# A change to a kernel

A Trainium2 kernel in Tile for eight cores. Each change is traced through the code before it is run; then its result is given, and at the end why.

## The inputs

From the reference program:

~~~python
kernel_name = 'mk_seq_preln_d1_jaxref_r8_961147'
_drawn_inputs = setup_float32
def setup_float32(seed: int=0):
    np.random.seed(seed)
    _w = jnp.asarray
    def _L0_attn_setup():
        import jax, jax.numpy as jnp
        import numpy as np
        import math
        B, S, DM = (1, 256, 512)
        H, HKV, HD = (32, 8, 128)
        EPS = 1e-06
        NEG_INF = -1e+30
        def _alibi_slopes(n_heads: int) -> np.ndarray:
            start = 2 ** (-2 ** (-(math.log2(n_heads) - 3)))
            return np.array([start * start ** i for i in range(n_heads)], dtype=np.float32)
        def _rmsnorm(t, w):
            tf = t.astype(jnp.float32)
            inv = jax.lax.rsqrt(jnp.mean(tf * tf, axis=-1, keepdims=True) + EPS)
            return (tf * inv * w).astype(t.dtype)
        key = jax.random.key(0)
        ks = jax.random.split(key, 5)
        std = 0.02
        return {'x': jax.random.normal(ks[0], (B, S, DM), dtype=jnp.float32), 'Wq': jax.random.normal(ks[1], (H * HD, DM), dtype=jnp.float32) * std, 'Wk': jax.random.normal(ks[2], (HKV * HD, DM), dtype=jnp.float32) * std, 'Wv': jax.random.normal(ks[3], (HKV * HD, DM), dtype=jnp.float32) * std, 'Wo': jax.random.normal(ks[4], (H * HD, DM), dtype=jnp.float32).T * (std / math.sqrt(2 * 32)), 'q_norm_w': jnp.ones((HD,), dtype=jnp.float32), 'k_norm_w': jnp.ones((HD,), dtype=jnp.float32)}
    _L0_attn_in = _L0_attn_setup()
    def _L0_ffn_setup():
        import jax, jax.numpy as jnp
        import numpy as np
        ALPHA = 32
        R = 16
        SCALING = ALPHA / R
        key = jax.random.key(0)
        k1, k2, k3, k4 = jax.random.split(key, 4)
        B_, S, D = (4, 256, 512)
        H, r, O = (8, R, 512)
        x = jax.random.normal(k1, (B_, S, D), dtype=jnp.float32)
        A = jax.random.normal(k2, (H, r, D), dtype=jnp.float32) * 0.02
        Bm = jax.random.normal(k3, (H, O, r), dtype=jnp.float32) * 0.02
        Wr = jax.random.normal(k4, (H, D), dtype=jnp.float32) * 0.02
        br = jnp.zeros((H,), dtype=jnp.float32)
        return {'x': x, 'A': A, 'B': Bm, 'Wr': Wr, 'br': br}
    _L0_ffn_in = _L0_ffn_setup()
    _d = {'L0_attn_x': _L0_attn_in['x'], 'L0_attn_Wq': _L0_attn_in['Wq'], 'L0_attn_Wk': _L0_attn_in['Wk'], 'L0_attn_Wv': _L0_attn_in['Wv'], 'L0_attn_Wo': _L0_attn_in['Wo'], 'L0_attn_q_norm_w': _L0_attn_in['q_norm_w'], 'L0_attn_k_norm_w': _L0_attn_in['k_norm_w'], 'L0_ffn_A': _L0_ffn_in['A'], 'L0_ffn_B': _L0_ffn_in['B'], 'L0_ffn_Wr': _L0_ffn_in['Wr'], 'L0_ffn_br': _L0_ffn_in['br']}
    _x0 = _d['L0_attn_x']
    _d['L0_attn_x'] = jax.random.normal(jax.random.fold_in(jax.random.key(0), 1), (2, 1024, 512), dtype=_x0.dtype)
    del _x0
    return _d
def setup_float32(seed=0):
    import zlib
    import numpy as np
    out = dict(_drawn_inputs(seed))
    spreads = {'L0_attn_q_norm_w': (1.0, 0.6), 'L0_attn_k_norm_w': (1.0, 0.6), 'L0_ffn_br': (0.0, 0.1)}
    factors = {'L0_attn_Wq': 3.269, 'L0_attn_Wk': 3.268}
    for name, (base, spread) in spreads.items():
        noise = np.random.default_rng([zlib.crc32(name.encode()), seed]).standard_normal(out[name].shape)
        drawn = base * np.exp(spread * noise) if base else spread * noise
        out[name] = jnp.asarray(drawn.astype(out[name].dtype))
    for name, factor in factors.items():
        out[name] = (out[name] * factor).astype(out[name].dtype)
    return out
def setup_inputs():
    return {k: jnp.asarray(v).astype(jnp.bfloat16) for k, v in setup_float32(0).items()}
~~~

## The kernel

This version passes the check below.

~~~python
import math
import numpy as np
from concourse import mybir
import concourse.bass as bass
from concourse.kernels.custom_comms.mesh import (
    tile_mesh_allgather_device,
    tile_mesh_reducescatter_device,
)
A = mybir.AluOpType
ET = mybir.EngineType
F = mybir.ActivationFunctionType
AX = mybir.AxisListType
BF = mybir.dt.bfloat16
F32 = mybir.dt.float32
GROUPS = [list(range(8))]
ALL = ("core_a", "core_b", "hbm")
B, S, D, HD, NH = 2, 1024, 512, 128, 4
CSHIFT = 8.0
NBINS = 44
PIECES = [(0, 0, 8), (1, 5, 3), (1, 2, 3), (1, 0, 2)]
FFN = [[0], [1], [3, 2]]
ROW = {0: 0, 1: 0, 3: 0, 2: 16 * PIECES[3][2]}
ROWS = [sum(16 * PIECES[k][2] for k in ks) for ks in FFN]
OF = {k: g for g, ks in enumerate(FFN) for k in ks}
UNITS = [(0, [h]) for h in range(NH)]
UNITS += [(1, [0, 1]), (1, [2, 3]), (2, [0, 1]), (2, [2, 3]), (3, [0, 1, 2, 3])]
TH = 13
def input_shard_spec():
    return {
        "L0_attn_Wq": (ALL, None),
        "L0_attn_Wk": (ALL, None),
        "L0_attn_Wv": (ALL, None),
        "L0_attn_Wo": (None, ALL),
    }
def _slopes():
    start = 2 ** (-2 ** (-(math.log2(32) - 3)))
    return np.array([start * start**i for i in range(32)], dtype=np.float32)
def merge(*streams):
    items = []
    for k, (st, lo, hi) in enumerate(streams):
        for i, f in enumerate(st):
            items.append((lo + (hi - lo) * (i + 0.5) / len(st), k, i, f))
    for _, _, _, f in sorted(items, key=lambda t: t[:3]):
        f()
def kernel(tc, ins, outs):
    nc = tc.nc
    x, out = ins["L0_attn_x"], outs[0]
    V, SC, PE, GP = nc.vector, nc.scalar, nc.tensor, nc.gpsimd
    negsl = np.ascontiguousarray(
        np.broadcast_to(-_slopes().reshape(8, 1, NH), (8, 128, NH)).astype(np.float32)
    )
    sl_dram = nc.inline_tensor(negsl, name="neg_slopes")
    id_dram = nc.inline_tensor(np.eye(128, dtype=np.float32), name="ident_f32")
    with (
        tc.sbuf_pool(name="const", bufs=1) as cp,
        tc.sbuf_pool(name="big", bufs=1) as big,
        tc.psum_pool(name="ps", bufs=1) as pp,
        tc.sbuf_pool(name="wk", bufs=2) as wk,
        tc.sbuf_pool(name="fin", bufs=2) as fin,
    ):
        xT = big.tile([128, 4, 2048], BF, name="xT")
        wT = big.tile([128, 4, 768], BF, name="wT")
        wTc = big.tile([128, 4, 768], BF, name="wTc")
        woT = big.tile([128, NH, D], BF, name="woT")
        qkT = [big.tile([128, 5, S], BF, name=f"qkT{b}") for b in range(B)]
        vext = [big.tile([128, 8, 130], BF, name=f"vext{b}") for b in range(B)]
        aT = [big.tile([128, NH, S], BF, name=f"aT{b}") for b in range(B)]
        dec = [big.tile([128, S], BF, name=f"dec{h}") for h in range(NH)]
        def one(shape, dt, name):
            return pp.tile(shape, dt, name=name, tag="one", bufs=4)
        SC.preload_act_table_set("natural_log_exp_and_others")
        xf = x[:, :, :].rearrange("b s d -> (b s) d")
        def load_x(t):
            nc.sync.dma_start_transpose(
                out=xT[:, :, t * 256 : (t + 1) * 256], in_=xf[t * 256 : (t + 1) * 256, :]
            )
        nc.sync.dma_start_transpose(out=wT[:, :, 0:512], in_=ins["L0_attn_Wq"][:, :])
        load_x(0)
        nc.sync.dma_start_transpose(out=wT[:, :, 512:640], in_=ins["L0_attn_Wk"][:, :])
        nc.sync.dma_start_transpose(out=wT[:, :, 640:768], in_=ins["L0_attn_Wv"][:, :])
        for t in range(1, 8):
            load_x(t)
        delta = cp.tile([128, S], F32, name="delta")
        GP.iota(delta[:], pattern=[[1, S]], base=0, channel_multiplier=-1, allow_small_or_imprecise_dtypes=True)
        GP.tensor_scalar_max(out=delta[:, 0:128], in0=delta[:, 0:128], scalar1=0.0)
        pid = nc.gpsimd.partition_id()
        pid_sp = nc.sync.partition_id()
        nsl = cp.tile([128, NH], F32, name="nsl")
        GP.dma_start(out=nsl[:], in_=sl_dram[bass.ds(pid, 1), :, :].rearrange("o p h -> (o p) h"))
        ident_f = cp.tile([128, 128], F32, name="ident_f")
        nsl_e = cp.tile([128, NH], F32, name="nsl_e")
        V.tensor_scalar(out=nsl_e[:], in0=nsl[:], scalar1=128e-6 / math.sqrt(128.0), scalar2=None, op0=A.mult)
        SC.dma_start(out=ident_f[:], in_=id_dram[:, :])
        wqk = cp.tile([128, 2, 128], BF, name="wqk")
        SC.dma_start(out=wqk[:, 0, :], in_=ins["L0_attn_q_norm_w"][:].unsqueeze(0).to_broadcast([128, 128]))
        SC.dma_start(out=wqk[:, 1, :], in_=ins["L0_attn_k_norm_w"][:].unsqueeze(0).to_broadcast([128, 128]))
        ident = cp.tile([128, 128], BF, name="ident")
        V.tensor_copy(ident[:], ident_f[:])
        meanm = cp.tile([128, 128], BF, name="meanm")
        V.memset(meanm[:], 1.0 / 512)
        ones = cp.tile([128, 1], BF, name="ones")
        V.memset(ones[:], 1.0 / 512)
        wq_w = cp.tile([128, 128], BF, name="wq_w")
        V.tensor_tensor(out=wq_w[:], in0=wqk[:, 0, :], in1=wqk[:, 1, :], op=A.mult)
        for b in range(B):
            GP.memset(vext[b][:, :, 128:130], 1.0)
        eps5 = cp.tile([128, 1], F32, name="eps5")
        V.memset(eps5[:], 1e-5)
        cbias = cp.tile([128, 1], F32, name="cbias")
        V.memset(cbias[:], CSHIFT)
        def decay(h):
            SC.activation(dec[h][:], delta[:], F.Exp, bias=cbias[:], scale=nsl[:, h : h + 1])
            GP.affine_select(
                out=dec[h][:, 0:128], in_=dec[h][:, 0:128], pattern=[[1, 128]],
                compare_op=A.is_ge, fill=0.0, base=0, channel_multiplier=-1,
            )
        awT = cp.tile([128, 4, 136], BF, name="awT")
        bT = cp.tile([128, D], BF, name="bT")
        xoT = [cp.tile([128, 4, M], BF, name=f"xoT{g}") for g, M in enumerate(ROWS)]
        vare = cp.tile([128, 16], F32, name="vare")
        rstd = cp.tile([128, 16], F32, name="rstd")
        EXS = math.sqrt(128.0) / 128e-6
        NT = 64 + NBINS + 1
        chk = cp.tile([128, NT], F32, name="chk")
        rls, acc = chk[:, 0:64], chk[:, 64 : 64 + NBINS]
        V.memset(acc, 1.0)
        lim = cp.tile([128, NT], F32, name="lim")
        V.memset(lim[:, 0:64], math.exp(10.0 - CSHIFT))
        V.memset(lim[:, 64 : 64 + NBINS], math.exp(62.0 + CSHIFT))
        V.memset(lim[:, 64 + NBINS : NT], math.exp(13.0))
        ones_f = cp.tile([128, 128], F32, name="ones_f")
        V.memset(ones_f[:], 1.0)
        bin_no = [0]
        def center(lo, hi):
            mp = one([128, 512], F32, "mean_ps")
            for c in range(4):
                PE.matmul(mp[:, 0 : hi - lo], lhsT=meanm[:], rhs=wT[:, c, lo:hi], start=c == 0, stop=c == 3)
            mb = wk.tile([128, 512], BF, name="mb")
            SC.activation(mb[:, 0 : hi - lo], mp[:, 0 : hi - lo], F.Copy)
            for c in range(4):
                V.tensor_tensor(out=wTc[:, c, lo:hi], in0=wT[:, c, lo:hi], in1=mb[:, 0 : hi - lo], op=A.subtract)
        def warm(n):
            wp = one([128, 128], F32, "warm_ps")
            for _ in range(n):
                PE.matmul(wp[:], lhsT=meanm[:], rhs=meanm[:], start=True, stop=True)
        xsq = {}
        def squares(eng, lo, hi, cs=range(4)):
            if lo not in xsq:
                xsq[lo] = wk.tile([128, 4, (hi - lo) * 128], BF, name="xsq", bufs=3)
            c0, c1 = cs[0], cs[-1] + 1
            xg = xT[:, c0:c1, lo * 128 : hi * 128]
            if eng is SC:
                SC.activation(xsq[lo][:, c0:c1, :], xg, F.Square)
            else:
                eng.tensor_tensor(out=xsq[lo][:, c0:c1, :], in0=xg, in1=xg, op=A.mult)
        def stats_mm(lo, hi, st):
            n = hi - lo
            for t in range(n):
                tok = slice((lo + t) * 128, (lo + t + 1) * 128)
                for c in range(4):
                    PE.matmul(st[:, t : t + 1], lhsT=xT[:, c, tok], rhs=ones[:], start=c == 0, stop=c == 3)
                for c in range(4):
                    PE.matmul(
                        st[:, n + t : n + t + 1], lhsT=xsq[lo][:, c, t * 128 : (t + 1) * 128], rhs=ones[:], start=c == 0, stop=c == 3
                    )
        def stats_post(lo, hi, st):
            n = hi - lo
            m2 = wk.tile([128, 4], F32, name="m2")
            SC.activation(m2[:, 0:n], st[:, 0:n], F.Square)
            V.scalar_tensor_tensor(out=vare[:, lo:hi], in0=st[:, n : 2 * n], scalar=1e-5, in1=m2[:, 0:n], op0=A.add, op1=A.subtract)
        def stats_fin(lo, hi):
            n = hi - lo
            lnv = wk.tile([128, 4], F32, name="lnv")
            SC.activation(lnv[:, 0:n], vare[:, lo:hi], F.Ln)
            SC.activation(rstd[:, lo:hi], lnv[:, 0:n], F.Exp, scale=-0.5)
        def qkv_ps(T):
            if T % 2 == 0 and T < TH:
                ps = pp.tile([128, S], F32, name="qkv_ps", tag="sp", bufs=2)
                return ps[:, 0:512], ps[:, 512:768], ps[:, 0:640], ps[:, 768:800]
            return one([128, 512], F32, "pq")[:], one([128, 256], F32, "pk")[:], None, None
        def qkv_mm(T, ps, lo, hi):
            for c in range(4):
                PE.matmul(ps, lhsT=xT[:, c, T * 128 : (T + 1) * 128], rhs=wTc[:, c, lo:hi], start=c == 0, stop=c == 3)
        def qkv(T):
            ps = qkv_ps(T)
            qkv_mm(T, ps[0], 0, 512)
            qkv_mm(T, ps[1], 512, 768)
            return ps
        tiles = {}
        us = {}
        def qkv_evac(T):
            pq, pk, pqk, _ = tiles[T]
            u = us[T] = wk.tile([128, 640], BF, name="u", bufs=5)
            if pqk is not None:
                SC.activation(u[:], pqk, F.Copy)
            else:
                SC.activation(u[:, 0:512], pq, F.Copy)
                SC.activation(u[:, 512:640], pk[:, 0:128], F.Copy)
        def qkv_square(T):
            sq = wk.tile([128, 5, 128], BF, name="sq", bufs=3)
            uh = us[T][:].rearrange("p (h d) -> p h d", h=5)
            GP.tensor_tensor(out=sq[:, 0:2], in0=uh[:, 0:2], in1=uh[:, 0:2], op=A.mult)
            V.tensor_tensor(out=sq[:, 2:5], in0=uh[:, 2:5], in1=uh[:, 2:5], op=A.mult)
            return sq
        def qkv_v(T):
            SC.activation(vext[T // 8][:, T % 8, 0:128], tiles[T][1][:, 128:256], F.Copy, scale=rstd[:, T : T + 1])
        def qkv_sum(sq):
            sh = wk.tile([128, 5, 64], BF, name="sh", bufs=3)
            V.tensor_tensor(out=sh[:], in0=sq[:, :, 0:64], in1=sq[:, :, 64:128], op=A.add)
            ss = wk.tile([128, 5], F32, name="ss", bufs=3)
            V.tensor_reduce(out=ss[:], in_=sh[:], axis=AX.X, op=A.add)
            return ss
        rr = {}
        def qkv_r(T, ss):
            r = wk.tile([128, 5], F32, name="r", bufs=3)
            SC.activation(r[:], ss[:], F.Ln, bias=vare[:, T : T + 1], scale=1.0 / 128e-6)
            SC.activation(r[:], r[:], F.Exp, scale=-0.5)
            rr[T] = r
        def qkv_norm(T):
            b, bt = T // 8, T % 8
            u, r = us[T], rr[T]
            qkn = u
            uq, uk = u[:, 0:512].rearrange("p (h d) -> p h d", h=4), u[:, 512:640]
            GP.tensor_tensor(out=uk, in0=uk, in1=r[:, 4:5].to_broadcast([128, 128]), op=A.mult)
            V.tensor_tensor(out=uq, in0=uq, in1=r[:, 0:4].unsqueeze(2).to_broadcast([128, 4, 128]), op=A.mult)
            GP.tensor_tensor(out=uk, in0=uk, in1=wq_w[:], op=A.mult)
            nc.sync.dma_start_transpose(out=qkT[b][:, :, bt * 128 : (bt + 1) * 128], in_=qkn[:])
        xo = [cp.tile([M, D], BF, name=f"xo{g}") for g, M in enumerate(ROWS)]
        a_nat = cp.tile([128, D], BF, name="a_nat")
        wr_nat = cp.tile([8, D], BF, name="wr_nat")
        b_nat = cp.tile([128, 4, 8, 16], BF, name="b_nat")
        br_t = cp.tile([128, 8], BF, name="br_t")
        def late_loads():
            nc.sync.dma_start_transpose(out=woT[:], in_=ins["L0_attn_Wo"][:, :])
            nc.sync.dma_start(out=a_nat[:], in_=ins["L0_ffn_A"][:, :, :].rearrange("h r d -> (h r) d"))
            nc.sync.dma_start(out=wr_nat[:], in_=ins["L0_ffn_Wr"][:, :])
            for c in range(4):
                nc.sync.dma_start(
                    out=b_nat[:, c],
                    in_=ins["L0_ffn_B"][:, c * 128 : (c + 1) * 128, :].rearrange("h o r -> o h r"),
                )
            nc.sync.dma_start(out=br_t[:], in_=ins["L0_ffn_br"][:].unsqueeze(0).to_broadcast([128, 8]))
            for k, (b, f0, nf) in enumerate(PIECES):
                src = x[b, f0 * 128 : (f0 + nf) * 128, :].rearrange("(f s p) d -> s p f d", s=8, p=16)
                nc.sync.dma_start(
                    out=xo[OF[k]][ROW[k] : ROW[k] + 16 * nf, :], in_=src[bass.ds(pid_sp, 1), :, :, :].rearrange("o p f d -> (o p) f d")
                )
        def ffn_center():
            am = wk.tile([128, 2], F32, name="am", bufs=1)
            V.tensor_reduce(out=am[:, 0:1], in_=a_nat[:], axis=AX.X, op=A.add)
            V.tensor_reduce(out=am[0:8, 1:2], in_=wr_nat[:], axis=AX.X, op=A.add)
            V.tensor_scalar(out=am[:, 0:1], in0=am[:, 0:1], scalar1=1.0 / 512, scalar2=None, op0=A.mult)
            V.tensor_scalar(out=am[0:8, 1:2], in0=am[0:8, 1:2], scalar1=1.0 / 512, scalar2=None, op0=A.mult)
            V.tensor_scalar(out=a_nat[:], in0=a_nat[:], scalar1=am[:, 0:1], scalar2=None, op0=A.subtract)
            V.tensor_scalar(out=wr_nat[:], in0=wr_nat[:], scalar1=am[0:8, 1:2], scalar2=None, op0=A.subtract)
        def ffn_prep():
            tp = one([128, 4, 136], BF, "tp")
            for c in range(4):
                PE.transpose(tp[:, c, 0:128], a_nat[:, c * 128 : (c + 1) * 128], ident[:])
                PE.transpose(tp[:, c, 128:136], wr_nat[:, c * 128 : (c + 1) * 128], ident[0:8, 0:8])
            V.tensor_copy(awT[:], tp[:])
            tp = one([128, 512], BF, "tp")
            for c in range(4):
                PE.transpose(tp[:, c * 128 : (c + 1) * 128], b_nat[:, c].rearrange("p h r -> p (h r)"), ident[:])
            V.tensor_copy(bT[:], tp[:])
            for k, M in enumerate(ROWS):
                tp = one([128, 4, M], BF, "tp")
                for c in range(4):
                    PE.transpose(tp[:, c, :], xo[k][:, c * 128 : (c + 1) * 128], ident[0:M, 0:M])
                V.tensor_copy(xoT[k][:], tp[:])
        def bins_of(units):
            bins = []
            for u in sorted(units, key=lambda u: (-u[2], u[0], u[1])):
                for bn in bins:
                    if sum(v[2] for v in bn) + u[2] <= S:
                        bn.append(u)
                        break
                else:
                    bins.append([u])
            return bins
        def att_scores(k, hs, P):
            b, f0, nf = PIECES[k]
            ilo, ihi = f0 * 128, (f0 + nf) * 128
            units = [(h, jb, ihi - max(ilo, 128 * jb)) for h in hs for jb in range(f0 + nf)]
            def do(gi, bn):
                sp = pp.tile([128, S], F32, name="sp", tag="sp", bufs=2)
                off = 0
                pos = []
                for h, jb, n in bn:
                    pos.append(off)
                    done = 0
                    while done < n:
                        w = min(n - done, 512 - (off + done) % 512)
                        PE.matmul(
                            sp[:, off + done : off + done + w],
                            lhsT=qkT[b][:, 4, jb * 128 : (jb + 1) * 128],
                            rhs=qkT[b][:, h, ihi - n + done : ihi - n + done + w],
                            start=True, stop=True,
                        )
                        done += w
                    off += n
                e = wk.tile([128, S], BF, name="e", bufs=3)
                nb = bin_no[0]
                bin_no[0] += 1
                SC.activation(e[:, 0:off], sp[:, 0:off], F.Exp, scale=EXS, accum_out=acc[:, nb : nb + 1])
                pt = wk.tile([128, S], BF, name=f"pt{gi}")
                for (h, jb, n), o in zip(bn, pos):
                    x0 = ihi - n - 128 * jb
                    (GP if k == 0 and gi == 3 and hs != [0] else V).tensor_tensor(out=pt[:, o : o + n], in0=e[:, o : o + n], in1=dec[h][:, x0 : x0 + n], op=A.mult)
                    P[h, jb] = (pt, o, ihi - n)
            return [lambda gi=gi, bn=bn: do(gi, bn) for gi, bn in enumerate(bins_of(units))]
        def att_values(k, hs, P):
            b, f0, nf = PIECES[k]
            res = []
            on = {}
            def grp(h, u0):
                if u0 == f0:
                    on[h] = wk.tile([128, 8 if b == 0 else 3, 128], BF, name=f"on{b}", bufs=2 if b == 0 else 4)
                ibs = list(range(u0, min(u0 + 3, f0 + nf)))
                pv = one([128, 3, 129], F32, "pv")
                for u, ib in enumerate(ibs):
                    for jb in range(ib + 1):
                        pt, o, i0 = P[h, jb]
                        c0 = o + ib * 128 - i0
                        PE.matmul(pv[:, u, :], lhsT=pt[:, c0 : c0 + 128], rhs=vext[b][:, jb, 0:129], start=jb == 0, stop=jb == ib)
                n = len(ibs)
                rl = rls[:, (b * 4 + h) * 8 + u0 : (b * 4 + h) * 8 + u0 + n]
                V.reciprocal(rl, pv[:, 0:n, 128])
                V.tensor_tensor(
                    out=on[h][:, u0 - f0 : u0 - f0 + n, :], in0=pv[:, 0:n, 0:128],
                    in1=rl.unsqueeze(2).to_broadcast([128, n, 128]), op=A.mult,
                )
            def tr(h):
                if b == 0 and h < 3:
                    nc.sync.dma_start_transpose(
                        out=aT[b][:, h, :].rearrange("p (t q) -> p t q", t=8), in_=on[h][:].rearrange("p t d -> p (t d)")
                    )
                    return
                tp = one([128, S], BF, "tpa")
                for f in range(nf):
                    PE.transpose(tp[:, f * 128 : (f + 1) * 128], on[h][:, f, :], ident[:])
                dst = aT[b][:, h, f0 * 128 : (f0 + nf) * 128]
                if b == 0:
                    V.tensor_copy(dst, tp[:, 0 : nf * 128])
                else:
                    SC.activation(dst, tp[:, 0 : nf * 128], F.Copy)
            for i, h in enumerate(hs):
                for u0 in range(f0, f0 + nf, 3):
                    res.append(lambda h=h, u0=u0: grp(h, u0))
            return res, [lambda h=h: tr(h) for h in hs]
        parts, reds = {}, {}
        part3 = cp.tile([128, PIECES[3][2], D + 2], BF, name="part3")
        V.memset(part3[:, :, D : D + 2], 0.0)
        def proj(k):
            b, f0, nf = PIECES[k]
            def do(f):
                if f == 0:
                    parts[k] = part3 if k == 3 else fin.tile([128, nf, D], BF, name=f"part{min(k, 1)}", bufs=1 + min(k, 1))
                wp = one([128, D], F32, "wp")
                for h in range(NH):
                    PE.matmul(wp[:], lhsT=aT[b][:, h, (f0 + f) * 128 : (f0 + f + 1) * 128], rhs=woT[:, h, :], start=h == 0, stop=h == 3)
                if f % 2 == 0:
                    SC.activation(parts[k][:, f, 0:D], wp[:], F.Copy)
                else:
                    V.tensor_copy(parts[k][:, f, 0:D], wp[:])
            def rs():
                g = OF[k]
                w = D + 2 if g == 2 else D
                if g not in reds:
                    reds[g] = fin.tile([ROWS[g], w], BF, name=f"red{g}", bufs=1)
                dst = reds[g][ROW[k] : ROW[k] + 16 * nf, 0 : D + 2 if k == 3 else D]
                tile_mesh_reducescatter_device(
                    tc, dst, parts[k][:], "R (S p) f n -> S (p f) n", replica_groups=GROUPS, op=A.add
                )
            return [lambda f=f: do(f) for f in range(nf)] + [rs]
        st = {}
        def ffn_a(g):
            M = ROWS[g]
            red = reds[g]
            tp = one([128, 4, M], BF, "tpf")
            for c in range(4):
                PE.transpose(tp[:, c, :], red[:, c * 128 : (c + 1) * 128], ident[0:M, 0:M])
            rT = fin.tile([128, 4, M], BF, name="rT")
            SC.activation(rT[:], tp[:], F.Copy)
            x1 = fin.tile([M, D], F32, name="x1")
            V.tensor_tensor(out=x1[:], in0=red[:, 0:D], in1=xo[g][:], op=A.add)
            bs = fin.tile([M, 6], F32, name="bs")
            V.bn_stats(out=bs[:], in_=x1[:])
            mv = fin.tile([M, 2], F32, name="mv")
            V.bn_aggr(out=mv[:], in_=bs[:])
            rs = fin.tile([M, 1], F32, name="rs")
            SC.activation(rs[:], mv[:, 1:2], F.Ln, bias=eps5[0:M, :])
            SC.activation(rs[:], rs[:], F.Exp, scale=-0.5)
            st[g] = (rT, rs, x1)
        def ffn_b(g):
            M = ROWS[g]
            rT, rs, x1 = st[g]
            lp = one([128, 8 + M], F32, "lp")
            for n_, t_ in enumerate((xoT[g], rT)):
                for c in range(4):
                    PE.matmul(lp[0:M, 0:8], lhsT=t_[:, c, :], rhs=awT[:, c, 128:136], start=n_ + c == 0, stop=n_ == 1 and c == 3)
            for n_, t_ in enumerate((xoT[g], rT)):
                for c in range(4):
                    PE.matmul(lp[:, 8 : 8 + M], lhsT=awT[:, c, 0:128], rhs=t_[:, c, :], start=n_ + c == 0, stop=n_ == 1 and c == 3)
            low = fin.tile([128, M], F32, name="low")
            SC.activation(low[:], lp[:, 8 : 8 + M], F.Copy)
            lg = fin.tile([M, 8], F32, name="lg")
            V.scalar_tensor_tensor(out=lg[:], in0=lp[0:M, 0:8], scalar=rs[:], in1=br_t[0:M, :], op0=A.mult, op1=A.add)
            nm = fin.tile([M, 1], F32, name="nm")
            V.tensor_reduce(out=nm[:], in_=lg[:], axis=AX.X, op=A.max, negate=True)
            es = fin.tile([M, 8, 16], BF, name="es")
            sm = fin.tile([M, 1], F32, name="sme")
            SC.activation(es[:], lg[:].unsqueeze(2).to_broadcast([M, 8, 16]), F.Exp, bias=nm[:], accum_out=sm[:])
            rc = fin.tile([M, 1], F32, name="rc")
            V.reciprocal(rc[:], sm[:])
            V.tensor_scalar(out=rc[:], in0=rc[:], scalar1=rs[:], scalar2=256.0, op0=A.mult, op1=A.mult)
            st[g] = (low, es, rc, x1)
        def ffn_c(g):
            M = ROWS[g]
            low, es, rc, x1 = st[g]
            et = one([128, M], BF, "et")
            PE.transpose(et[:], es[:].rearrange("p h r -> p (h r)"), ident[0:M, 0:M])
            loT = fin.tile([128, M], BF, name="loT")
            V.tensor_tensor(out=loT[:], in0=low[:], in1=et[:], op=A.mult)
            st[g] = (loT, rc, x1)
        def ffn_d(g):
            M = ROWS[g]
            loT, rc, x1 = st[g]
            fp = one([M, D], F32, "fp")
            PE.matmul(fp[:], lhsT=loT[:], rhs=bT[:], start=True, stop=True)
            y = fin.tile([M, D], BF, name="y")
            V.scalar_tensor_tensor(out=y[:], in0=fp[:], scalar=rc[:], in1=x1[:], op0=A.mult, op1=A.add)
            ev = fin.tile([M, 8, D], BF, name="ev")
            tile_mesh_allgather_device(tc, ev[:], y[:], "R P F -> S P R F", replica_groups=GROUPS)
            for k in FFN[g]:
                b, f0, nf = PIECES[k]
                dst = out[b, f0 * 128 : (f0 + nf) * 128, :].rearrange("(f s p) d -> p f s d", s=8, p=16)
                (SC if k == 3 else nc.sync).dma_start(out=dst, in_=ev[ROW[k] : ROW[k] + 16 * nf])
        def guard():
            nt = NT + 64
            ok = wk.tile([128, nt], F32, name="ok", bufs=1)
            V.tensor_tensor(out=ok[:, 0:NT], in0=chk[:], in1=lim[:], op=A.is_le)
            V.tensor_scalar(out=ok[:, NT:nt], in0=rls, scalar1=math.exp(-75.0), scalar2=None, op0=A.is_ge)
            okc = wk.tile([128, 1], F32, name="okc", bufs=1)
            V.tensor_reduce(out=okc[:], in_=ok[:], axis=AX.X, op=A.add)
            cnt = one([128, 1], F32, "okp")
            PE.matmul(cnt[:], lhsT=ones_f[:], rhs=okc[:], start=True, stop=True)
            V.tensor_scalar(
                out=part3[:, 0, D : D + 2], in0=cnt[:].to_broadcast([128, 2]), scalar1=128.0 * nt - 0.5, scalar2=None, op0=A.is_lt
            )
        def read_guard():
            fi = fin.tile([1, 1], mybir.dt.int32, name="fi", bufs=1)
            V.tensor_scalar(out=fi[:], in0=reds[2][0:1, D : D + 1], scalar1=1.0, scalar2=None, op0=A.min)
            return fi
        def slow_tile(b, T, hs=range(NH)):
            n = (T + 1) * 128
            GP.iota(delta[:, 0:n], pattern=[[-1, n]], base=T * 128, channel_multiplier=1, allow_small_or_imprecise_dtypes=True)
            for h in hs:
                sp = pp.tile([128, S], F32, name="sp", tag="sp", bufs=2)
                for lo in range(0, n, 512):
                    hi = min(lo + 512, n)
                    PE.matmul(sp[:, lo:hi], lhsT=qkT[b][:, h, T * 128 : n], rhs=qkT[b][:, 4, lo:hi], start=True, stop=True)
                z = wk.tile([128, S], F32, name="z", tag="xsq", bufs=3)
                V.scalar_tensor_tensor(out=z[:, 0:n], in0=delta[:, 0:n], scalar=nsl_e[:, h : h + 1], in1=sp[:, 0:n], op0=A.mult, op1=A.add)
                GP.affine_select(
                    out=z[:, n - 128 : n], in_=z[:, n - 128 : n], pattern=[[-1, 128]],
                    compare_op=A.is_ge, fill=-1e30, base=0, channel_multiplier=1,
                )
                nm = wk.tile([128, 1], F32, name="nmx")
                V.tensor_reduce(out=nm[:], in_=z[:, 0:n], axis=AX.X, op=A.max, negate=True)
                V.tensor_scalar(out=nm[:], in0=nm[:], scalar1=EXS, scalar2=None, op0=A.mult)
                p = wk.tile([128, S], BF, name="p", tag="e", bufs=3)
                SC.activation(p[:, 0:n], z[:, 0:n], F.Exp, bias=nm[:], scale=EXS)
                tp = one([128, S], BF, "tps")
                for j in range(T + 1):
                    PE.transpose(tp[:, j * 128 : (j + 1) * 128], p[:, j * 128 : (j + 1) * 128], ident[:])
                pT = wk.tile([128, S], BF, name="pT", tag="pt0", bufs=2)
                V.tensor_copy(pT[:, 0:n], tp[:, 0:n])
                pv = one([128, 129], F32, "pvs")
                for j in range(T + 1):
                    PE.matmul(pv[:], lhsT=pT[:, j * 128 : (j + 1) * 128], rhs=vext[b][:, j, 0:129], start=j == 0, stop=j == T)
                on = wk.tile([128, 128], BF, name="ons", tag="on1", bufs=4)
                rl = wk.tile([128, 1], F32, name="rlx")
                V.reciprocal(rl[:], pv[:, 128:129])
                V.tensor_scalar(out=on[:], in0=pv[:, 0:128], scalar1=rl[:], scalar2=None, op0=A.mult)
                tq = one([128, 128], BF, "tqs")
                PE.transpose(tq[:], on[:], ident[:])
                V.tensor_copy(aT[b][:, h, T * 128 : n], tq[:])
        def ffn(k):
            return [lambda f=f: f(k) for f in (ffn_a, ffn_b, ffn_c, ffn_d)]
        with tc.manual_schedule(engines={ET.PE, ET.Activation, ET.DVE, ET.Pool, ET.SP}):
            warm(34)
            center(0, 512)
            warm(8)
            tiles[0], tiles[1] = qkv_ps(0), qkv_ps(1)
            squares(V, 0, 2)
            decay(0)
            qkv_mm(0, tiles[0][0], 0, 512)
            decay(1)
            center(512, 768)
            decay(2)
            qkv_mm(1, tiles[1][0], 0, 512)
            stats_mm(0, 2, tiles[0][3])
            qkv_mm(0, tiles[0][1], 512, 768)
            stats_post(0, 2, tiles[0][3])
            stats_fin(0, 2)
            qkv_mm(1, tiles[1][1], 512, 768)
            squares(V, 2, 4)
            sqs, sss = {}, {}
            GROUP = {2: (2, 4), 4: (4, 8), 8: (8, 12), 12: (12, 16)}
            def step(T):
                if 2 <= T < 16:
                    tiles[T] = qkv_ps(T)
                    if T in GROUP:
                        stats_mm(*GROUP[T], tiles[T][3])
                    qkv_mm(T, tiles[T][0], 0, 512)
                    qkv_mm(T, tiles[T][1], 512, 768)
                if 2 <= T:
                    qkv_r(T - 2, sss[T - 2])
                    qkv_norm(T - 2)
                if T in GROUP:
                    stats_post(*GROUP[T], tiles[T][3])
                if T < 16:
                    qkv_evac(T)
                if 1 <= T < 17:
                    sss[T - 1] = qkv_sum(sqs[T - 1])
                    qkv_v(T - 1)
                if T in GROUP:
                    stats_fin(*GROUP[T])
                if T < 16:
                    sqs[T] = qkv_square(T)
                if T == 1:
                    squares(V, 4, 8)
                if T in (4, 5, 6, 7):
                    squares(GP, 12, 16, [T - 4])
                if T in (4, 5):
                    squares(V, 8, 12, range(T * 2 - 8, T * 2 - 6))
                if T == 7:
                    decay(3)
                if T == 6:
                    junk = wk.tile([128, 4, 128], BF, name="junk", tag="mb", bufs=2)
                    SC.activation(junk[:], wTc[:, :, 640:768], F.Square, accum_out=chk[:, 64 + NBINS : NT])
            for T in range(TH):
                step(T)
            Ps = [{} for _ in UNITS]
            bins = att_scores(UNITS[0][0], UNITS[0][1], Ps[0])
            for T in range(TH, 16):
                step(T)
                if bins:
                    bins.pop(0)()
            for f in bins:
                f()
            step(16)
            step(17)
            late_loads()
        with tc.manual_schedule(engines={ET.PE}):
            units = UNITS
            fills = {
                2: [ffn_center],
                3: [ffn_prep],
                4: proj(0),
                6: proj(1) + ffn(0)[0:1],
                7: ffn(0)[1:4],
                8: proj(2) + ffn(1)[0:2],
            }
            left = []
            for n, (k, hs) in enumerate(units):
                vals, trs = att_values(k, hs, Ps[n])
                nxt = att_scores(units[n + 1][0], units[n + 1][1], Ps[n + 1]) if n + 1 < len(units) else []
                merge((vals, 0, 1), (nxt, 0, 1), (left, 0.12, 0.2), (fills.get(n, []), 0.25, 1))
                left = trs
            for f in left:
                f()
            p3 = proj(3)
            for f in p3[:-1] + [guard, p3[-1]]:
                f()
            for f in ffn(1)[2:4]:
                f()
            fa, fb, fc, fd = ffn(2)
            fa()
            fi = read_guard()
            for f in (fb, fc, fd):
                f()
            assert bin_no[0] <= NBINS
            unsafe = nc.values_load(fi[0:1, 0:1], min_val=0, max_val=1)
            with tc.If(unsafe != 0, preferred_fallthrough_block=False):
                for b in range(B):
                    for T in range(8):
                        slow_tile(b, T)
                V.memset(part3[:, :, D : D + 2], 0.0)
                reds.clear()
                for g, ks in enumerate(FFN):
                    for f in sum([proj(k) for k in ks], []) + ffn(g):
                        f()
~~~

## The check

Each version is built for the chip and then run in the instruction-level simulator with its race detector on. The run must end, and the outputs must be finite and agree with the reference within bounds. A version can fail by a data race, a semaphore race, a deadlock, NaN or inf, wrong values, a read of memory that it has not written, or a refusal by the build. The simulator fills memory that was never written with NaN and refuses most reads of bytes that still belong to an earlier tile. Tile gives a tile its slot at its first write; tiles of one tag take their slots in the order in which the code first writes them, while other ready work may be reordered; a deadlock over slots is found when the kernel is built. The race detector takes semaphore waits and drains, with what follows from them, as order. Queue order serves between TensorE's matmuls and transposes, except in the row-tile case below; on another engine it does not order a compute instruction's write after an earlier compute instruction's read, whatever the distance. It also counts as data races, when nothing orders them, two engines on one PSUM bank and 32-partition quadrant, reads included; two matmuls from different row tiles of one tiling mode into one bank and quadrant; and two Pool instructions in which different Q7 cores both read or both write the same 16 partitions, the cores being counted from each operand's start partition. A wait on an engine's compute instruction covers its earlier compute instructions. Most reads of SBUF or PSUM bytes last written under another tensor's name are refused, padding included.

## Change 1, to the kernel above

~~~diff
--- before.py
+++ after.py
@@ -123,7 +123,7 @@
         NT = 64 + NBINS + 1
         chk = cp.tile([128, NT], F32, name="chk")
         rls, acc = chk[:, 0:64], chk[:, 64 : 64 + NBINS]
-        V.memset(acc, 1.0)
+        V.memset(chk[:], 1.0)
         lim = cp.tile([128, NT], F32, name="lim")
         V.memset(lim[:, 0:64], math.exp(10.0 - CSHIFT))
         V.memset(lim[:, 64 : 64 + NBINS], math.exp(62.0 + CSHIFT))
@@ -253,21 +253,23 @@
             V.tensor_scalar(out=am[0:8, 1:2], in0=am[0:8, 1:2], scalar1=1.0 / 512, scalar2=None, op0=A.mult)
             V.tensor_scalar(out=a_nat[:], in0=a_nat[:], scalar1=am[:, 0:1], scalar2=None, op0=A.subtract)
             V.tensor_scalar(out=wr_nat[:], in0=wr_nat[:], scalar1=am[0:8, 1:2], scalar2=None, op0=A.subtract)
-        def ffn_prep():
+        def prep_a():
             tp = one([128, 4, 136], BF, "tp")
             for c in range(4):
                 PE.transpose(tp[:, c, 0:128], a_nat[:, c * 128 : (c + 1) * 128], ident[:])
                 PE.transpose(tp[:, c, 128:136], wr_nat[:, c * 128 : (c + 1) * 128], ident[0:8, 0:8])
             V.tensor_copy(awT[:], tp[:])
+        def prep_b():
             tp = one([128, 512], BF, "tp")
             for c in range(4):
                 PE.transpose(tp[:, c * 128 : (c + 1) * 128], b_nat[:, c].rearrange("p h r -> p (h r)"), ident[:])
             V.tensor_copy(bT[:], tp[:])
-            for k, M in enumerate(ROWS):
-                tp = one([128, 4, M], BF, "tp")
-                for c in range(4):
-                    PE.transpose(tp[:, c, :], xo[k][:, c * 128 : (c + 1) * 128], ident[0:M, 0:M])
-                V.tensor_copy(xoT[k][:], tp[:])
+        def prep_x(k):
+            M = ROWS[k]
+            tp = one([128, 4, M], BF, "tp")
+            for c in range(4):
+                PE.transpose(tp[:, c, :], xo[k][:, c * 128 : (c + 1) * 128], ident[0:M, 0:M])
+            V.tensor_copy(xoT[k][:], tp[:])
         def bins_of(units):
             bins = []
             for u in sorted(units, key=lambda u: (-u[2], u[0], u[1])):
@@ -436,17 +438,32 @@
                 b, f0, nf = PIECES[k]
                 dst = out[b, f0 * 128 : (f0 + nf) * 128, :].rearrange("(f s p) d -> p f s d", s=8, p=16)
                 (SC if k == 3 else nc.sync).dma_start(out=dst, in_=ev[ROW[k] : ROW[k] + 16 * nf])
-        def guard():
-            nt = NT + 64
-            ok = wk.tile([128, nt], F32, name="ok", bufs=1)
+        okp = []
+        def guard_most():
+            ok = wk.tile([128, NT + 64], F32, name="ok", bufs=1)
             V.tensor_tensor(out=ok[:, 0:NT], in0=chk[:], in1=lim[:], op=A.is_le)
-            V.tensor_scalar(out=ok[:, NT:nt], in0=rls, scalar1=math.exp(-75.0), scalar2=None, op0=A.is_ge)
-            okc = wk.tile([128, 1], F32, name="okc", bufs=1)
+            V.tensor_scalar(out=ok[:, NT:], in0=rls, scalar1=math.exp(-75.0), scalar2=None, op0=A.is_ge)
+            for o in (0, NT):
+                V.memset(last_piece(ok[:, o : o + 64]), 0.0)
+            okc = wk.tile([128, 1], F32, name="okc")
             V.tensor_reduce(out=okc[:], in_=ok[:], axis=AX.X, op=A.add)
+            okp.append(okc)
+        def last_piece(t):
+            return t.rearrange("p (b h u) -> p b h u", b=2, h=4)[:, 1, :, 0 : PIECES[3][2]]
+        def guard_last():
+            n = 4 * PIECES[3][2]
+            ok = wk.tile([128, 2, 4, n // 4], F32, name="okl", bufs=1)
+            V.tensor_scalar(out=ok[:, 0], in0=last_piece(rls), scalar1=math.exp(10.0 - CSHIFT), scalar2=None, op0=A.is_le)
+            V.tensor_scalar(out=ok[:, 1], in0=last_piece(rls), scalar1=math.exp(-75.0), scalar2=None, op0=A.is_ge)
+            okc = wk.tile([128, 1], F32, name="okc")
+            V.tensor_reduce(out=okc[:], in_=ok[:].rearrange("p a h u -> p (a h u)"), axis=AX.X, op=A.add)
+            okp.append(okc)
             cnt = one([128, 1], F32, "okp")
-            PE.matmul(cnt[:], lhsT=ones_f[:], rhs=okc[:], start=True, stop=True)
+            for i, t in enumerate(okp):
+                PE.matmul(cnt[:], lhsT=ones_f[:], rhs=t[:], start=i == 0, stop=i == 1)
             V.tensor_scalar(
-                out=part3[:, 0, D : D + 2], in0=cnt[:].to_broadcast([128, 2]), scalar1=128.0 * nt - 0.5, scalar2=None, op0=A.is_lt
+                out=part3[:, 0, D : D + 2], in0=cnt[:].to_broadcast([128, 2]),
+                scalar1=128.0 * (NT + 64) - 0.5, scalar2=None, op0=A.is_lt,
             )
         def read_guard():
             fi = fin.tile([1, 1], mybir.dt.int32, name="fi", bufs=1)
@@ -524,17 +541,20 @@
                     qkv_evac(T)
                 if 1 <= T < 17:
                     sss[T - 1] = qkv_sum(sqs[T - 1])
-                    qkv_v(T - 1)
+                    if T <= TH:
+                        qkv_v(T - 1)
                 if T in GROUP:
                     stats_fin(*GROUP[T])
+                if TH <= T < 16:
+                    qkv_v(T)
                 if T < 16:
                     sqs[T] = qkv_square(T)
                 if T == 1:
                     squares(V, 4, 8)
                 if T in (4, 5, 6, 7):
                     squares(GP, 12, 16, [T - 4])
-                if T in (4, 5):
-                    squares(V, 8, 12, range(T * 2 - 8, T * 2 - 6))
+                if T in (3, 4):
+                    squares(V, 8, 12, range(T * 2 - 6, T * 2 - 4))
                 if T == 7:
                     decay(3)
                 if T == 6:
@@ -555,26 +575,26 @@
             late_loads()
         with tc.manual_schedule(engines={ET.PE}):
             units = UNITS
+            a0, b0, c0, d0 = ffn(0)
+            a1, b1, c1, d1 = ffn(1)
             fills = {
-                2: [ffn_center],
-                3: [ffn_prep],
-                4: proj(0),
-                6: proj(1) + ffn(0)[0:1],
-                7: ffn(0)[1:4],
-                8: proj(2) + ffn(1)[0:2],
+                2: [([ffn_center], 0.25, 1)],
+                3: [([prep_a, prep_b] + [lambda k=k: prep_x(k) for k in range(3)], 0.3, 1)],
+                4: [(proj(0), 0.25, 0.75)],
+                6: [(proj(1), 0.25, 0.9), ([a0], 0.15, 0.25), ([b0], 0.6, 0.7)],
+                7: [([c0], 0, 0.1), ([d0], 0.4, 0.6)],
+                8: [(proj(2), 0.25, 0.8), ([a1], 0.2, 0.3), ([b1], 0.7, 0.8), ([guard_most], 0.6, 0.7)],
             }
             left = []
             for n, (k, hs) in enumerate(units):
                 vals, trs = att_values(k, hs, Ps[n])
                 nxt = att_scores(units[n + 1][0], units[n + 1][1], Ps[n + 1]) if n + 1 < len(units) else []
-                merge((vals, 0, 1), (nxt, 0, 1), (left, 0.12, 0.2), (fills.get(n, []), 0.25, 1))
+                merge((vals, 0, 1), (nxt, 0, 1), (left, 0.12, 0.2), *fills.get(n, []))
                 left = trs
             for f in left:
                 f()
             p3 = proj(3)
-            for f in p3[:-1] + [guard, p3[-1]]:
-                f()
-            for f in ffn(1)[2:4]:
+            for f in [guard_last] + p3 + [c1, d1]:
                 f()
             fa, fb, fc, fd = ffn(2)
             fa()
~~~

### Trace

1. The hunks in order.
- `V.memset(chk[:], 1.0)` replaces the memset of `acc`: all 109 fp32 columns of `chk`.
- `ffn_prep` splits into `prep_a`, `prep_b`, `prep_x(k)`, with PSUM tag "one" as before.
- `guard` splits into `guard_most` and `guard_last`: SBUF `ok` [128,173], new `okl` [128,2,4,2], and `okc` now with the default 2 bufs; one PSUM tile `cnt` takes two matmuls.
- `step`: `qkv_v` comes earlier from T=13, and `squares(V, 8, 12, ...)` moves from T=4,5 to T=3,4 (tag `xsq`, 3 bufs).
- `fills` becomes streams with their own intervals; the tail becomes `[guard_last] + p3 + [c1, d1]`.

2. Is `qkv_v` run once per T? `if T <= TH` inside `1 <= T < 17` gives T-1 = 0..12. `if TH <= T < 16` gives 13, 14, 15. Step 13 runs both `qkv_v(12)` and `qkv_v(13)`; step 16 runs none. All 16 are covered once. `qkv_v(13)` needs `rstd[:, 13]`: `GROUP[12] = (12, 16)`, so `stats_fin(12, 16)` ran in step 12. Its `pk` is written by `qkv_mm(13, ..., 512, 768)` earlier in step 13.

3. Slots of "one" and "sp" there. T=13, 14 and 15 take `pq` and `pk` from "one" (4 bufs); both are now released within their own step, `pk` sooner than before. `tiles[12]` is in "sp", read last by `qkv_v(12)` in step 13, before the first `bins.pop(0)()`. That bin takes the slot of T=10, which `qkv_v(10)` finished in step 11; the next takes T=12's. No wait points forward.

4. Do the `squares` ranges cover all chunks? T=3 gives range(0,2), T=4 gives range(2,4): chunks 0..3, before `stats_mm(8, 12)` in step 8. First writes of tag `xsq`: lo=0, lo=2, lo=4 (step 1), lo=8 (step 3), lo=12 (step 4). lo=8 reuses lo=0's slot, whose reader `stats_mm(0, 2)` ran before the steps. lo=12 reuses lo=2's, read in step 2. lo=8 now comes before lo=12, yet neither waits on a later instruction. VectorE could stall in step 3 for tokens 1024..1535, which are `load_x(4)` and `load_x(5)`; those are issued on SP before any `qkv_norm` transpose, so the stall ends.

5. `guard_most` inputs. It sits at 0.65 in unit 8, where `grp` calls fall at 0.125, 0.375, 0.625 and 0.875. So `in0=chk[:]` covers the last head's two `rls` entries before `V.reciprocal` writes them. Unwritten memory? `V.memset(chk[:], 1.0)` writes them under the name `chk`, which closes it. The later reciprocal is a write after a read of the same columns; Tile tracks tile accesses and places the semaphores, and nothing in `guard_most` depends on that reciprocal. Every `acc` column in use belongs to scores traced by unit 7 (`nxt` there is unit 8's); the remainder stay 1.0. Column 108 is written by `junk`'s `accum_out` in step 6; an overwritten or added-to 1.0 both fit a limit of exp(13).

6. Which entries are masked? `rls` index is `(b * 4 + h) * 8 + u`. `last_piece` takes b=1, all h, u in 0:2, which is PIECES[3] = (1, 0, 2): 8 columns. The offsets o=0 and o=109 match the `is_le` block's first 64 columns and the `is_ge` block 109:173. The slice shape is [128,4,2], a two-level free pattern on VectorE in SBUF fp32, with all operands starting at partition 0. Zeroing follows both compares in code and overlaps them, so it is ordered.

7. The count. `guard_most` sums 173 - 16 = 157 per partition, `guard_last` 8 + 8 = 16. The matmuls with `ones_f` give 128·157 + 128·16 = 22144, against the threshold 128·173 - 0.5 = 22143.5, so the safe result is 0 and one failed test gives 1. Small integers in fp32 are exact. `start=i == 0, stop=i == 1` opens a single group in `cnt`'s own bank; the Trainium skill's PSUM page has the first matmul of a group clear the bits and the next add, which these flags do.

8. Two `okc` tiles live together: wk's default is 2 bufs and no third `okc` is allocated. `ok` and `okl` have one use each. `ok[:, 0]` of `okl` is [128,4,2], equal to `last_piece(rls)`. The reduction reads a contiguous 16-element view into fp32. Growth is tens of bytes plus padding; no sum is needed.

9. Is `guard_last` too early? It follows `left`, so all unit 8 `grp` calls are traced. It writes `part3[:, 0, 512:514]`, after the memset and before `rs` of piece 3, last in `p3`; `proj(3)` writes only 0:D. The reducescatter reads both.

10. Merged order. Unit 3: five prep items over 0.3..1, after `ffn_center` in unit 2. Unit 4: `proj(0)` first at 0.278, after the head-3 `tr` at 0.16; `rs` at 0.722. Unit 6: `a0` at 0.2 (`reds[0]` exists from unit 4), `b0` at 0.65, `proj(1)` first at 0.331, after `tr` at 0.14 and 0.18. Unit 7: `c0` 0.05, `d0` 0.5. Unit 8: `a1` 0.25 (`reds[1]` from unit 6), `proj(2)` from 0.319 with `rs` at 0.731, `b1` 0.75. Every producer precedes its consumer.

11. Could `a0` block PE on a collective that needs later PE work? `reds[0]` depends on every core's `proj(0)`, traced in unit 4 on all cores. Collective order stays rs0, rs1, ag0, rs2, rs3, ag1, ag2, alike on each core. The helpers' bodies are not printed.

12. "one" holds 4 and every new filler opens and drains its tile within itself (`prep_x`'s `tp`, `cnt`), so interleaving leaves no five held at once. In `fin`, `x1` goes a0, a1, a2, with `d0` traced before a2's reuse. `x1`, `es` and `rc` of group 1 live across the tail with 2 bufs, and `c1`, `d1` precede `fa`.

13. Weighing: the riskiest new access is `guard_most` reading `rls` entries not yet computed. The memset of all of `chk` closes the read, and the zeroed masks plus `guard_last` close the count. Nothing certain or merely possible is left as a fault on the printed lines; what remains is the unseen helpers and slot timing. A pass is forecast.

Verdict before the run: it passes the check (chance of passing: 87 in 100).

### Result

The version passed the check.

## Why change 1 passed

A near version read memory that it had not written, or went out of bounds:

~~~text
concourse.bass_interp.WorkerFailure: Worker process crashed during simulation: 1 (exit code 1), 2 (exit code 1), 3 (exit code 1), 4 (exit code 1), 5 (exit code 1), 6 (exit code 1), 7 (exit code 1), 8 (exit code 1)
Worker 1 raised RuntimeError: Attempt to read data for sbuf tensor chk_172 (id: 38) accessed memory that's partially uninitialized
(The other workers' errors are in this exception's `raised`, and on stderr.)
~~~

From that version to this one:

~~~diff
--- before.py
+++ after.py
@@ -124,5 +124,5 @@
         chk = cp.tile([128, NT], F32, name="chk")
         rls, acc = chk[:, 0:64], chk[:, 64 : 64 + NBINS]
-        V.memset(acc, 1.0)
+        V.memset(chk[:], 1.0)
         lim = cp.tile([128, NT], F32, name="lim")
         V.memset(lim[:, 0:64], math.exp(10.0 - CSHIFT))
~~~

The easiest break was the early check. Piece 3 gives one `grp` per head, at 0.125, 0.375, 0.625 and 0.875 of unit 8, and `guard_most` falls at 0.65. Its `in0=chk[:]` and `in0=rls` therefore cover head 3's columns 56 and 57 before `V.reciprocal(rl, pv[:, 0:n, 128])` writes them. `V.memset(chk[:], 1.0)` gives all 109 columns a value first.

The near version had only `V.memset(acc, 1.0)`, columns 64 to 107. Its message names `chk_172` as "partially uninitialized". The instruction is not named; but the two compares in `guard_most` are the only reads of `chk` that cover columns not yet written, so the reader is one of them. In the kernel before the change `guard` came after every unit, when all reciprocals and `junk`'s column 108 were written, so the smaller memset sufficed.

The early values do not affect the result: `V.memset(last_piece(ok[:, o : o + 64]), 0.0)` clears 16 entries, and `guard_last` tests those 8 columns twice after the last unit. The count is 128·157 + 128·16 = 22144, above the limit of 22143.5.

The deciding rule, that a read like that of these two compares must find written bytes even if its result is later discarded, comes from the message and the stated check.

On a chip. No chip run of this version is shown, and a pass in the simulator leaves that open.

The trace in hindsight. The forecast was right. Step 5 decided it: it placed `guard_most` before the last reciprocal and named the memset of all of `chk`. Steps 6 and 7 closed the masking and the count. The recount agrees: 13 + 3 calls of `qkv_v`, mask offsets 0 and 109, 157 + 16 = 173, and the merge positions 0.278, 0.722, 0.331, 0.319 and 0.731. Step 11 rested on the collective helpers, whose bodies are left out; the pass settles that this order of collectives completes in the simulator and that the build finds no deadlock over the slots of "one" and `fin`. The trace named no second fault.

To carry over. When a whole-buffer check is moved ahead of the last writes to that buffer, list the columns not yet written at its new place and find the line that initialises them; masking the result afterwards does not make the read legal for the checker.
